# A change to a kernel

A Trainium2 kernel in raw Bass. Each change is traced through the code before it is run; then its result is given, and at the end why.

## The inputs

From the reference program:

~~~python
kernel_name = 'mk_flamingo_gated_d1_seqx_r4_21a56a'
~~~

The reference program's inputs, by name, type and shape:

~~~text
x: float32 [2, 1024, 256]
ctx_1024: float32 [2, 77, 256]
g_xattn: float32 [1]
g_ffn: float32 [1]
L0_xattn_Wq: float32 [256, 1024]
L0_xattn_Wkv: float32 [256, 2048]
L0_xattn_Wo: float32 [1024, 256]
L0_xattn_null_kv: float32 [2, 64]
L0_xattn_q_scale: float32 [64]
L0_xattn_k_scale: float32 [64]
L0_xattn_ln_in_g: float32 [256]
L0_xattn_ln_in_b: float32 [256]
L0_xattn_ln_ctx_g: float32 [256]
L0_xattn_ln_ctx_b: float32 [256]
L0_xattn_ln_out_g: float32 [256]
L0_xattn_ln_out_b: float32 [256]
L0_ffn_Wm: float32 [3072, 256]
L0_ffn_Wp: float32 [256, 3072]
L0_ffn_Wc1: float32 [64, 256]
L0_ffn_Wc2: float32 [3072, 64]
~~~

## The kernel

This version passes the check below. Parts that the changes do not touch are left out, as marked.

~~~python
from contextlib import ExitStack
import concourse.bass as bass
from concourse import mybir
F32 = mybir.dt.float32
F32R = mybir.dt.float32r
I32 = mybir.dt.int32
ALU = mybir.AluOpType
ACT = mybir.ActivationFunctionType
AX = mybir.AxisListType
P = 128
HEADS, HD = 16, 64
SCALE = 8.0
LN_EPS = 1e-5
NORM_EPS = 1e-12
R = 0.7
RSQRT_GUESS = float(0x5F3759DF)
SPREAD = 64
class Chain:
    def __init__(self, eng, sem):
        self.eng, self.sem, self.n = eng, sem, 0
    def put(self, instruction):
        self.n += 1
        instruction.then_inc(self.sem, 1)
    def do(self, instruction):
        self.put(instruction)
        self.eng.wait_ge(self.sem, self.n)
# ... lines 27 to 34 left out
def flamingo_block(nc, x, ctx_in, g_xattn, g_ffn, Wq, Wkv, Wo, null_kv, q_scale, k_scale,
                   ln_in_g, ln_in_b, ln_ctx_g, ln_ctx_b, ln_out_g, ln_out_b,
                   WmT, WpT, Wc1T, Wc2T, WqT, out):
    B, N, D = x.shape
    J = ctx_in.shape[1]
    KEYS = J + 1
    PACK = HEADS * KEYS
# ... lines 42 to 44 left out
    TILES = B * N // P
    TPB = TILES // B
    CT = 4
    CW = CT * P
    CH = TILES // CT
    CPB = CH // B
    DK = D // P
    FULL = WmT.shape[1]
    ITER = FULL // 3
    FT = ITER // P
    FTF = FULL // P
    HID = Wc1T.shape[1]
# ... lines 57 to 61 left out
    NEW_MAX = R * ITER * B
# ... lines 63 to 67 left out
    with es:
# ... lines 69 to 86 left out
        ident = place("ident", [P, P], F32)
        ones_b = place("ones_b", [P, P], F32)
        small = place("small", [P, SMALL], F32)
        part_i = place("part_i", [P, 1], I32)
        flag = place("flag", [1, 1], I32)
# ... lines 92 to 95 left out
        rT = place("rT", [HID, P], F32)
# ... lines 97 to 131 left out
        wm_raw = place("wm_raw", [P, DK, ITER], F32)
        wp_raw = place("wp_raw", [P, FT, D], F32)
# ... lines 134 to 147 left out
        Wmh = place("Wmh", [P, DK, ITER], F32R, o_a)
        Wml = place("Wml", [P, DK, ITER], F32R, o_a + DK * ITER * 4)
        assert 2 * DK * ITER * 4 <= 2 * AB
# ... lines 151 to 167 left out
        w_c2 = place("w_c2", [HID, FULL], F32, o_e)
        over = place("over", [P, FULL], F32, o_e + FULL * 4)
        assert 2 * FULL * 4 <= o_raw - o_e
        ck = place("ck", [P, FULL], F32, o_xn1)
        assert FULL * 4 <= QC * XN
        ps = es.enter_context(nc.psum_tensor("ps", [P, 8, 512], F32))
# ... lines 174 to 177 left out
        BC = (3, 4)
# ... lines 179 to 183 left out
        def cols(name, n):
            col[name] = slice(used[0], used[0] + n)
            used[0] += n
            return small[:, col[name]]
        XG = [(0, 4), (4, 8), (8, 12), (12, 16)]
        RG = [(0, 4), (4, 8), (8, 12), (12, 16)]
        gates = cols("gates", 2)
        tg = cols("tg", 2)
        par = cols("par", 14)
# ... lines 193 to 196 left out
        qk = cols("qk", 1)
        st_x = cols("st_x", 6 * (TILES - CT)).rearrange("p (k s) -> p k s", k=TILES - CT)
        mv_x = cols("mv_x", 2 * (TILES - CT)).rearrange("p (k s) -> p k s", k=TILES - CT)
        vr_x = cols("vr_x", 2 * (TILES - CT)).rearrange("p (s k) -> p s k", s=2)
        rs_all = cols("rs_all", B + TILES)
        nb_all = cols("nb_all", B + TILES)
        rs_x, nb_x = rs_all[:, B:], nb_all[:, B:]
        st_n = cols("st_n", 18).rearrange("p (n s) -> p n s", n=3)
        mv_n = cols("mv_n", 12).rearrange("p (q n s) -> p q n s", q=2, n=3)
        var_n = cols("var_n", 6).rearrange("p (q n) -> p q n", q=2)
        rs_n = cols("rs_n", 3 * (TILES + 3)).rearrange("p (t n) -> p t n", n=3)
        nb_n = cols("nb_n", 3 * (TILES + 3)).rearrange("p (t n) -> p t n", n=3)
        rt_n = cols("rt_n", 6).rearrange("p (q n) -> p q n", q=2)
        rs_f, nb_f = (a[:, 3:, 2] for a in (rs_n, nb_n))
        ss = cols("ss", TILES * HEADS)
        rq = cols("rq", TILES * HEADS)
        rqt = cols("rqt", CT * HEADS)
        den = cols("den", 2 * HEADS).rearrange("p (a h) -> p a h", a=2)
        rden = cols("rden", 2 * HEADS).rearrange("p (a h) -> p a h", a=2)
        kss = cols("kss", B * HEADS)[0:KEYS]
# ... lines 217 to 226 stand in the diff
            nbytes = 4
            for s in shape[1:]:
                nbytes *= s
            nbytes = (nbytes + 31) // 32 * 32
            g_at[0] += nbytes
            assert g_at[0] <= o_end, name
            return place(name, shape, dt, g_at[0] - nbytes)
        TOK = CH * CW
        gx = later("gx", [P, DK, TOK])
        gn = later("gn", [P, DK, TOK])
        ghm = later("ghm", [P, CH, CW])
        gwm = later("gwm", [P, DK, P])
        gwp = later("gwp", [P, D])
        grow = later("grow", [P, FULL])
        gtmp = later("gtmp", [P, FULL])
        geq = later("geq", [P, FULL])
        gidx = later("gidx", [P, FULL])
        gidx_i = later("gidx_i", [P, FULL], I32)
# ... lines 245 to 259 left out
        y_out = [sem(f"y_out{c}") for c in range(CH)]
# ... lines 261 to 263 left out
        pool_chain, dve_chain, act_chain = sem("pool_chain"), sem("dve_chain"), sem("act_chain")
# ... lines 265 to 268 left out
        pe_q, squared, ss_ready, rq_max, rq_guess, rq_ready = map(
            sem, ("pe_q", "squared", "ss_ready", "rq_max", "rq_guess", "rq_ready"))
# ... lines 271 to 277 left out
        filled, pe_par, z_first = sem("filled"), sem("pe_par"), sem("z_first")
        wm_hi, wm_lo, wp_hi, wp_lo = map(sem, ("wm_hi", "wm_lo", "wp_hi", "wp_lo"))
        zf_ready, pe_cT, xc_hi, xc_lo = map(sem, ("zf_ready", "pe_cT", "xc_hi", "xc_lo"))
        pe_h, h_hi, h_lo, pe_y, y_ready = map(sem, ("pe_h", "h_hi", "h_lo", "pe_y", "y_ready"))
# ... lines 282 to 287 left out
        search_pe, search_dve, ck_copied, flag_ready = map(
            sem, ("search_pe", "search_dve", "ck_copied", "flag_ready"))
        g_w, g_h, g_relu, g_y, g_add, g_small, g_pe, g_copy, g_iota, g_out, g_sum, g_z, g_turn = map(
            sem, ("g_w", "g_h", "g_relu", "g_y", "g_add", "g_small", "g_pe", "g_copy", "g_iota", "g_out", "g_sum",
# ... lines 292 to 295 left out
        g_out2 = [sem(f"g_out{c}") for c in range(CH)]
# ... lines 297 to 315 left out
        def kb_block(b, g, s):
            return KB[HD * s:HD * s + HD, b, 4 * g:4 * g + 4, KEYS * s:KEYS * s + KEYS]
# ... lines 318 to 320 left out
        def general_dve(dve):
# ... lines 322 to 326 left out
            dve.wait_ge(g_iota, 3)
# ... lines 328 to 334 left out
            for t in range(TILES):
                dve.tensor_scalar(z[:, 0, :], resid[:, t, :], rs_f[:, t:t + 1], nb_f[:, t:t + 1],
                                  ALU.mult, ALU.add).then_inc(g_z, 1)
# ... lines 338 to 343 left out
            dve.sem_inc(g_y, CH)
            dve.sem_inc(g_relu, CH)
            dve.sem_inc(g_add, CH)
            K = 24 + 4 * B * FTF
            with dve.Fori(0, 3) as s:
                at = [2]
                def do(ins):
                    at[0] += 1
                    ins.then_inc(g_sum, 1)
                    dve.wait_ge(g_sum, s * K + at[0])
                do(dve.memset(gn[:, :, :], 0.0))
                dve.memset(gs[:, 30:31], 0.0)
                with dve.Fori(0, FTF) as j:
                    n0 = CH * (s * FTF + j)
                    for c in range(CH):
                        dve.wait_ge(g_y, n0 + CH + c + 1)
# ... lines 360 to 362 left out
                        dve.tensor_tensor(dst, dst, src, ALU.add).then_inc(g_add, 1)
                dve.wait_ge(g_add, CH * (s * FTF + FTF) + CH)
                do(dve.tensor_reduce(gp, gn[:, :, :].rearrange("p k (b t) -> p (k b) t", b=B), AX.X, ALU.add))
                dve.tensor_scalar(gp, gp, 1.0 / N, None, ALU.mult).then_inc(g_small, 1)
# ... lines 367 to 371 left out
                for b in range(B):
# ... lines 373 to 376 left out
                    with dve.Fori(0, FTF) as j:
# ... lines 378 to 381 left out
                        link(dve.tensor_scalar(gtmp[:, :], grow[:, :], mine, None, ALU.is_gt, ALU.add,
                                               accum_out=gs[:, 16:17]), 1)
# ... lines 384 to 406 left out
            for t in range(TILES):
# ... lines 408 to 410 left out
                dve.scalar_tensor_tensor(gout[:, t // CT % 2, t % CT, :], ps[:, t % 2, 0:D], tg[:, 1:2],
                                         resid[:, t, :], ALU.mult, ALU.add).then_inc(g_out, 1)
        @block.sync
        def _(sp):
# ... lines 415 to 438 left out
            sp.dma_start(wp_raw[:, :, :], wp_v[:, 0:FT, :]).then_inc(wm_in, 16)
            sp.dma_start(wm_raw[:, :, :], wm_v[:, :, 0:ITER]).then_inc(wm_in, 16)
            sp.wait_ge(pe_vw, TILES)
            sp.dma_start(w_c2[:, :], Wc2T).then_inc(wc_in, 16)
# ... lines 443 to 454 left out
            sp.wait_ge(flag_ready, 1)
            go = sp.value_load(flag[0:1, 0:1])
            with sp.If(go > 0):
                with sp.Fori(0, 3) as s:
                    with sp.Fori(0, FTF) as j:
                        sp.wait_ge(g_y, CH * (s * FTF + j) + CH)
# ... lines 461 to 470 left out
        def _(pool):
# ... lines 472 to 475 left out
            with nc.allow_non_contiguous_dma(reason="the null key for every head"):
                for b in range(B):
                    pool.dma_start(kn[J:KEYS, b, :].rearrange("o (h d) -> o h d", h=HEADS),
                                   null_kv[0:1, :].unsqueeze(1).to_broadcast([1, HEADS, HD])).then_inc(nullk_in, 16)
# ... lines 480 to 493 left out
            def add_attention(s):
# ... lines 495 to 499 left out
                pool.tensor_tensor(resid[:, s, :], resid[:, s, :], u[:, s % 2, :],
                                   ALU.add).then_inc(x1_ready, 1)
# ... lines 502 to 510 left out
            pool.iota(part_i[:, :], pattern=[[0, 1]], base=0, channel_multiplier=1).then_inc(g_iota, 1)
# ... lines 512 to 531 left out
            for t in range(9, TILES):
                pool.wait_ge(y_scaled, t - 8)
                pool.tensor_tensor(yo[:, t // CT % 2, t % CT, :], yo[:, t // CT % 2, t % CT, :], resid[:, t, :],
                                   ALU.add).then_inc(y_added, 1)
            pool.wait_ge(flag_ready, 1)
            go = pool.value_load(flag[0:1, 0:1])
            with pool.If(go > 0):
                pool.iota(gidx_i[:, :], pattern=[[1, FULL]], base=0, channel_multiplier=0).then_inc(g_iota, 1)
                pool.iota(gfid_i[:, :], pattern=[[P, FTF]], base=0, channel_multiplier=1).then_inc(g_iota, 1)
                pool.wait_ge(g_iota, 3)
# ... lines 542 to 544 left out
        def _(act):
# ... lines 546 to 610 left out
            def squares(i):
                act.wait_ge(pe_q, i + 1)
                if i:
                    act.wait_ge(ss_ready, i)
                b0 = QP[i][0]
                act.activation(sq[:, :], ps[:, b0:b0 + 2, :].rearrange("p b n -> p (b n)"),
                               ACT.Square).then_inc(squared, 1)
# ... lines 618 to 656 left out
            def probs_high(s, g):
                if s < 0:
                    return
                k0, k1 = PG[g]
                n = len(PG) * s + g
                act.wait_ge(pe_pT, n + 1)
                act.activation(ph[:, k0:k1, :],
                               ps[:, BT[n % 2], 0:P * (k1 - k0)].rearrange("p (m t) -> p m t", t=P),
                               ACT.Copy).then_inc(p_hi, 1)
            def ffn_in(f, k0=0, k1=CT):
                act.wait_ge(rs_ready, CT * f + k1 + 1)
                if f:
                    act.wait_ge(pe_cT, DK * f)
                else:
                    act.wait_ge(pe_xT, QC)
                for k in range(k0, k1):
                    s = CT * f + k
                    act.activation(z[:, k, :], resid[:, s, :], ACT.Identity, scale=rs_f[:, s:s + 1],
                                   bias=nb_f[:, s:s + 1]).then_inc(zf_ready, 1)
            def xc_high(f):
                for h in range(DK):
                    act.wait_ge(pe_cT, DK * f + h + 1)
                    act.activation(xch[f][:, h, :], ps[:, BCF[f][h], :], ACT.Copy).then_inc(xc_hi, 1)
            def hidden_high(n):
                f, j = n // FT, n % FT
                act.wait_ge(pe_h, n + 1)
                act.activation(hh[f][:, j, :], ps[:, hidden_bank(n), :], ACT.Relu,
                               accum_out=hs[:, j, f:f + 1]).then_inc(h_hi, 1)
            def wm_high(h):
                act.wait_ge(wm_in, 32)
                act.wait_ge(pe_scores, 3 * TPB)
                act.activation(Wmh[:, h, :], wm_raw[:, h, :], ACT.Copy).then_inc(wm_hi, 1)
            def wp_high(h):
                act.wait_ge(pe_q, TILES)
                act.activation(Wph[:, 4 * h:4 * h + 4, :], wp_raw[:, 4 * h:4 * h + 4, :], ACT.Copy).then_inc(wp_hi, 1)
# ... lines 692 to 704 left out
            squares(0)
            squares(1)
            key_blocks(0)
            key_blocks(1)
            squares(2)
# ... lines 710 to 712 left out
            squares(3)
# ... lines 714 to 718 left out
            squares(4)
            for n in range(6, 12):
                a_high(n)
            squares(5)
# ... lines 723 to 725 left out
            squares(6)
# ... lines 727 to 729 left out
            squares(7)
            for t in range(1, TILES):
                n = {9: 0, 10: 4, 13: 8, 14: 12}.get(t)
                probs_high(t - 1, 0)
                probs_high(t - 1, 1)
                exps(t)
                if t in TURN:
                    xn_high(TURN[t])
                if n is not None:
                    hidden_high(n)
# ... lines 740 to 746 stand in the diff
                if t == 9:
                    wp_high(0)
                if t >= 2:
# ... lines 750 to 761 stand in the diff
                if t >= 2:
# ... lines 763 to 770 stand in the diff
                    xc_high(1)
                if t == 14:
                    ffn_in(2)
# ... lines 774 to 783 stand in the diff
            ffn_in(3, 0, 2)
            hidden_high(2 * FT)
            ffn_in(3, 2, 3)
            hidden_high(2 * FT + 1)
            row_norms(t + 2)
            hidden_high(2 * FT + 2)
            ffn_in(3, 3, 4)
            for j in range(3, 6):
                hidden_high(2 * FT + j)
            xc_high(3)
# ... lines 794 to 797 left out
            act.wait_ge(h_lo, FT * CH)
            for n, bank in enumerate((0, 5, 3)):
                act.wait_ge(search_pe, 3 + n)
                act.activation(ck[:, ITER * n:ITER * n + ITER], ps[:, bank:bank + 2, :].rearrange("p b n -> p (b n)"),
                               ACT.Copy).then_inc(ck_copied, 1)
            act.wait_ge(tanh_done, 1)
            for t in range(9, TILES):
                if t == 12:
                    act.wait_ge(y_out[1], 16)
                act.wait_ge(pe_y, t + 1)
                act.activation(yo[:, t // CT % 2, t % CT, :], ps[:, y_bank(t), 0:D], ACT.Copy,
                               scale=tg[:, 1:2]).then_inc(y_scaled, 1)
            act.wait_ge(flag_ready, 1)
            go = act.value_load(flag[0:1, 0:1])
            with act.If(go > 0):
                with act.Fori(0, 3) as s:
                    with act.Fori(0, FTF) as j:
                        for c in range(CH):
                            act.wait_ge(g_h, CH * (s * FTF + j) + c + 1)
                            act.wait_ge(g_y, CH * (s * FTF + j) + CH)
# ... lines 818 to 827 left out
        def _(dve):
            chain = Chain(dve, dve_chain)
            do, put = chain.do, chain.put
# ... lines 831 to 834 left out
            def variances_in(b0, n, ctx):
                if ctx:
                    put(dve.tensor_scalar(vr_x[0:J, 0, 0:B], mv_x[0:J, 0:B, 1], LN_EPS, None, ALU.add))
                do(dve.tensor_scalar(vr_x[:, 0, b0:b0 + n], mv_x[:, b0:b0 + n, 1], 1.0 + LN_EPS, LN_EPS * LN_EPS,
                                     ALU.mult, ALU.add))
            def first_norm():
                dve.memset(vr_x[:, :, 0:B], 1.0).then_inc(filled, 1)
                dve.memset(mv_x[:, 0:B, :], 0.0).then_inc(filled, 1)
                dve.wait_ge(filled, 2)
                dve.wait_ge(ctx_dma, 16)
                for b in range(B):
                    put(dve.bn_stats(st_x[0:J, b, :], cx[:, b, :]))
                dve.wait_ge(x_in[0], 16)
                for k in range(CT):
                    (put if k < CT - 1 else do)(dve.bn_stats(st_x[:, B + k, :], resid[:, k, :]))
                for b in range(B):
                    put(dve.bn_aggr(mv_x[0:J, b, :], st_x[0:J, b, :]))
                for k in range(CT):
                    (put if k < CT - 1 else do)(dve.bn_aggr(mv_x[:, B + k, :], st_x[:, B + k, :]))
# ... lines 854 to 858 left out
            def later_stats(g):
                t0, t1 = XG[g]
                dve.wait_ge(x_in[g], 16)
                for t in range(t0, t1):
                    put(dve.bn_stats(st_x[:, t - CT, :], resid[:, t, :]))
            def later_norm():
                n = TILES - CT
                dve.wait_ge(dve_chain, chain.n)
                for k in range(n):
                    (put if k < n - 1 else do)(dve.bn_aggr(mv_x[:, k, :], st_x[:, k, :]))
# ... lines 869 to 872 left out
            def context():
                for b in range(B):
                    dve.tensor_scalar(cz[:, b, :], cx[:, b, :], rs_all[0:J, b:b + 1], nb_all[0:J, b:b + 1],
                                      ALU.mult, ALU.add).then_inc(cz_ready, 1)
            def xn_whole(c):
# ... lines 878 to 881 left out
                for k in range(DK):
                    dve.tensor_scalar(xf[:, k, :], ps[:, XB[c], QW * k:QW * k + QW], in_gb[:, 0, k:k + 1],
                                      in_gb[:, 1, k:k + 1], ALU.mult, ALU.add).then_inc(xn_full, 1)
            def sum_squares(i):
                dve.wait_ge(squared, i + 1)
                dve.tensor_reduce(ss[:, HEADS * i:HEADS * i + HEADS], sq[:, :].rearrange("p (h d) -> p h d", d=HD),
                                  AX.X, ALU.add).then_inc(ss_ready, 1)
            def sums_max(r):
                t0, t1 = RG[r]
                dve.wait_ge(ss_ready, t1)
                v = ss[:, HEADS * t0:HEADS * t1]
                dve.tensor_scalar(v, v, NORM_EPS * NORM_EPS, None, ALU.max).then_inc(rq_max, 1)
            def query_norms(r):
# ... lines 895 to 899 left out
                dve.scalar_tensor_tensor(y, tt, 1.5, y, ALU.add, ALU.mult).then_inc(rq_ready, 1)
            def scale_scores(t, g):
                h0, n = SG[g]
                if g == 0:
                    dve.wait_ge(rq_ready, [i for i, (a, b) in enumerate(RG) if a <= t < b][0] + 1)
# ... lines 905 to 928 left out
            def variances(t):
                n0, n1 = norms(t)
                par = t % 2
                dve.tensor_scalar(var_n[:, par, n0:n1], mv_n[:, par, n0:n1, 1], LN_EPS, None,
                                  ALU.add).then_inc(var_ready, 1)
            def inverse_roots(t):
# ... lines 935 to 940 left out
                do(dve.scalar_tensor_tensor(y, tt, 1.5, y, ALU.add, ALU.mult))
                dve.scalar_tensor_tensor(nb_n[:, t, n0:n1], mv_n[:, par, n0:n1, 0], -1.0, y,
                                         ALU.mult, ALU.mult).then_inc(rs_ready, 1)
            def probs_low(s, g):
                if s < 0:
                    return
                k0, k1 = PG[g]
                n = len(PG) * s + g
                dve.wait_ge(p_hi, n + 1)
                dve.tensor_tensor(pl[:, k0:k1, :],
                                  ps[:, BT[n % 2], 0:P * (k1 - k0)].rearrange("p (m t) -> p m t", t=P),
                                  ph[:, k0:k1, :].bitcast(F32), ALU.subtract).then_inc(p_lo, 1)
            def xc_low(f):
                for h in range(DK):
                    dve.wait_ge(xc_hi, DK * f + h + 1)
                    dve.tensor_tensor(xcl[f][:, h, :], ps[:, BCF[f][h], :],
                                      xch[f][:, h, :].bitcast(F32), ALU.subtract).then_inc(xc_lo, 1)
            def context_turned():
                dve.wait_ge(pe_czT, 1)
                for k in range(DK):
                    dve.tensor_scalar(cT[:, k, :], ps[:, 5, B * J * k:B * J * k + B * J],
                                      cx_gb[:, 0, k:k + 1], cx_gb[:, 1, k:k + 1],
                                      ALU.mult, ALU.add).then_inc(cT_ready, 1)
            def null_values():
                dve.wait_ge(zeroed, 2)
                for s in range(2):
                    half = slice(HD * s, HD * s + HD)
                    at = P + KEYS * s + J
                    dve.tensor_copy(VB[half, :, :, at:at + 1].rearrange("p i b o -> p (i b) o"),
                                    nv[half, :].unsqueeze(1).to_broadcast([HD, PAIRS * B, 1])).then_inc(nullv_put, 1)
            def key_sums(b):
                dve.wait_ge(k_squared, b + 1)
                do(dve.tensor_reduce(
                    krt[:, HEADS * b:HEADS * b + HEADS], ksq[:, b, :].rearrange("p (h d) -> p h d", d=HD),
                    AX.X, ALU.add))
                if b == B - 1:
                    dve.tensor_scalar(kss, krt, NORM_EPS * NORM_EPS, None, ALU.max).then_inc(kss_ready, 1)
            def scale_keys():
# ... lines 979 to 981 left out
                do(dve.scalar_tensor_tensor(krk, krt, 1.5, krk, ALU.add, ALU.mult))
                for b in range(B):
                    kv = kn[:, b, :].rearrange("p (h d) -> p h d", d=HD)
                    dve.tensor_tensor(kv, kv, krk[:, HEADS * b:HEADS * b + HEADS].unsqueeze(2).to_broadcast(
                        [KEYS, HEADS, HD]), ALU.mult).then_inc(khat_ready, 1)
# ... lines 987 to 997 left out
            def hidden_low(n):
                f, j = n // FT, n % FT
                dve.wait_ge(h_hi, n + 1)
# ... lines 1001 to 1004 left out
                dve.tensor_tensor(Wml[:, h, :], wm_raw[:, h, :], Wmh[:, h, :].bitcast(F32),
                                  ALU.subtract).then_inc(wm_lo, 1)
            def add_ffn(t):
                f, k = t // CT, t % CT
                if f >= 2 and k == 0:
                    dve.wait_ge(y_out[f - 2], 16)
# ... lines 1011 to 1016 stand in the diff
            context_turned()
            xn_whole(0)
            for h in range(DK):
                dve.wait_ge(wq_hi, h + 1)
                dve.tensor_tensor(Wql[:, h, :], wq_raw[:, h, :], Wqh[:, h, :].bitcast(F32),
                                  ALU.subtract).then_inc(wq_lo, 1)
# ... lines 1023 to 1027 left out
            sum_squares(0)
            later_stats(1)
            later_stats(2)
            sum_squares(1)
            later_stats(3)
            later_norm()
            sum_squares(2)
            for n in range(3):
                a_low(n)
            sum_squares(3)
# ... lines 1038 to 1043 left out
            sum_squares(4)
            for n in range(6, 12):
                a_low(n)
            sum_squares(5)
            for n in range(len(VWJ)):
                values_low(n)
            sum_squares(6)
# ... lines 1051 to 1055 left out
            sum_squares(7)
            for t in range(1, TILES):
# ... lines 1058 to 1062 left out
                probs_low(t - 1, 0)
                probs_low(t - 1, 1)
# ... lines 1065 to 1069 left out
                probs_low(t - 1, 2)
                if y is not None:
                    add_ffn(y)
                if n is not None:
                    hidden_low(n + 1)
                if t in (7, 8):
                    wm_low(t - 7)
                if t >= 2:
# ... lines 1078 to 1110 stand in the diff
            stats(t, 2)
            variances(t)
            inverse_roots(t)
            add_ffn(7)
            for j in range(2):
                hidden_low(2 * FT + j)
            t += 1
            stats(t, 2)
            variances(t)
            hidden_low(2 * FT + 2)
            inverse_roots(t)
            for j in range(3, 6):
                hidden_low(2 * FT + j)
            xc_low(3)
            for j in range(6, FT):
# ... lines 1126 to 1169 stand in the diff
                general_dve(dve)
            with dve.Else():
                dve.nop()
        @block.tensor
        def _(pe):
            def three(dst, lh, ll, rh, rl, first, last):
                pe.matmul(dst, lh, rh, start=first, stop=False)
                pe.matmul(dst, lh, rl, start=False, stop=False)
                return pe.matmul(dst, ll, rh, start=False, stop=last)
            def turn_x(c):
# ... lines 1180 to 1185 left out
                elif c == 2:
                    pe.wait_ge(squared, 3)
                elif c == 4:
                    pe.wait_ge(a_lo, 11)
                elif c >= 5:
                    pe.wait_ge(squared, TPB + 2 * (c - 5))
                for h in range(DK):
                    for k in range(QT):
                        at = QW * h + P * k
                        mm = pe.transpose(ps[:, XB[c], at:at + P], z[:, (QT * c + k) % CT, P * h:P * h + P], ident[:, :])
                mm.then_inc(pe_xT, 1)
            def queries(i, halves=(0, 1)):
                c, k0 = i // QT, P * (i % QT)
                if 0 in halves:
# ... lines 1200 to 1204 left out
                    elif i == 1:
                        pe.wait_ge(k_copied, 4)
                    elif i == 2:
                        pe.wait_ge(squared, 2)
                    elif i == 3:
                        pe.wait_ge(kb_put, 4 * B)
                    elif i == 4:
                        pe.wait_ge(xn_full, DK * 4)
                    elif i == 5:
# ... lines 1214 to 1216 left out
                if 1 in halves and i in (8, 10, 12):
                    pe.wait_ge(xn_full, DK * (6 + (i - 8) // 2))
                for n in halves:
# ... lines 1220 to 1223 left out
                if 1 in halves:
                    mm.then_inc(pe_q, 1)
            def turn_parameters():
                pe.wait_ge(gb_in, 16 * 4)
                pe.wait_ge(par_in, 16 * 6)
                pe.transpose(ps[:, 7, 0:7], rows[0:7, 0:P], ident[0:7, 0:7])
                pe.transpose(ps[:, 7, 7:11], rows[0:4, P:2 * P], ident[0:4, 0:4]).then_inc(pe_par, 1)
            def context_turn():
                pe.wait_ge(cz_ready, B)
                for k in range(DK):
                    for b in range(B):
                        mm = pe.transpose(ps[:, 5, J * (B * k + b):J * (B * k + b) + J],
                                          cz[:, b, P * k:P * k + P], ident[0:J, 0:J])
# ... lines 1237 to 1245 left out
            def values():
                pe.wait_ge(wv_in, 16)
                for g, (i0, n) in enumerate(VG):
# ... lines 1249 to 1258 left out
            def key_turns(b):
                pe.wait_ge(khat_ready, b + 1)
                for i in range(PAIRS):
# ... lines 1262 to 1268 left out
                    pe.transpose(ps[:, KTB[b][i // 4], KEYS * (i % 4):KEYS * (i % 4) + KEYS],
                                 kn[:, b, P * i:P * i + P], ident[0:KEYS, 0:KEYS]).then_inc(pe_kT, 1)
# ... lines 1271 to 1286 left out
            def values_times_wo(n):
# ... lines 1288 to 1293 left out
                elif n == 2:
                    pe.wait_ge(a_lo, 9)
                elif n == 3:
                    pe.wait_ge(a_lo, 10)
                elif n >= 4:
                    pe.wait_ge(vw_lo, n - 3)
                for r in range(2):
                    lo, hi = P * (m + r), min(P * (m + r) + P, PACK)
                    pairs = [i for i in range(PAIRS) if PAIRW * i < hi and PAIRW * (i + 1) > lo]
                    for i in pairs:
                        at = P + lo - PAIRW * i
# ... lines 1305 to 1307 left out
            def scores(t, g):
                c, k0, b = t // QT, P * (t % QT), t // TPB
# ... lines 1310 to 1320 left out
            def attend(s, g):
                if s < 0:
                    return
                b = s // TPB
# ... lines 1325 to 1333 left out
            def turn_probs(s, g):
# ... lines 1335 to 1337 left out
                if g == 0:
# ... lines 1339 to 1342 left out
                    for f, after in enumerate((8, 12)):
# ... lines 1344 to 1348 left out
                for m in range(k0, k1):
                    mm = pe.transpose(ps[:, BT[n % 2], P * (m - k0):P * (m - k0) + P],
                                      E[:, s % 2, P * m:P * m + P], ident[:, :])
                mm.then_inc(pe_pT, 1)
            def turn_ffn_in(f, after):
# ... lines 1354 to 1356 left out
                elif f == 2:
# ... lines 1358 to 1360 left out
                for h in range(DK):
                    for k in range(CT):
                        mm = pe.transpose(ps[:, BCF[f][h], P * k:P * k + P], z[:, k, P * h:P * h + P], ident[:, :])
                    mm.then_inc(pe_cT, 1)
            def hidden_tile(n):
# ... lines 1366 to 1373 left out
                elif n in (8, 9, 16, 17):
                    pe.wait_ge(y_ready, {8: 3, 9: 4, 16: 5, 17: 6}[n])
                elif n in (18, 19):
                    pe.wait_ge(p_lo, 3 * TILES)
                else:
                    pe.wait_ge(h_lo, n - 1 if n < 16 else n - 3)
                for k in range(DK):
                    w = slice(P * j, P * j + P)
# ... lines 1382 to 1394 stand in the diff
                elif t == 7:
                    pe.wait_ge(xc_lo, DK * 3)
                elif t == 8:
# ... lines 1398 to 1410 stand in the diff
            turn_x(0)
            keys(0)
            turn_x(1)
            keys(1)
            values()
            queries(0)
# ... lines 1417 to 1438 left out
            for t in range(1, TILES):
# ... lines 1440 to 1447 left out
                if t <= TPB:
                    queries(TPB - 1 + t, (0,))
                elif n is not None:
                    hidden_tile(n)
                elif y is not None:
                    project(y)
# ... lines 1454 to 1459 left out
                if t <= TPB:
                    queries(TPB - 1 + t, (1,))
                elif n is not None:
                    hidden_tile(n + 2)
                    hidden_tile(n + 3)
                elif y is not None:
                    project(y + 1)
# ... lines 1467 to 1471 left out
            project(6)
            attend(t - 1, 0)
            turn_probs(t - 1, 2)
            attend(t - 1, 1)
            attend(t - 1, 2)
            project(7)
            for j in range(6):
                hidden_tile(2 * FT + j)
# ... lines 1480 to 1523 stand in the diff
                for t in range(TILES):
                    pe.wait_ge(g_z, 2 * t + 1)
                    for k in range(DK):
                        mm = pe.transpose(ps[:, t % 2, P * k:P * k + P], z[:, 0, P * k:P * k + P], ident[:, :])
                    mm.then_inc(g_turn, 1)
                with pe.Fori(0, 3) as s:
                    pe.wait_ge(g_small, s * G_SMALL + 1)
                    pe.sem_inc(held, 1)
                    with pe.Fori(0, FTF) as j:
                        n0 = CH * (s * FTF + j)
                        pe.wait_ge(g_w, (s * FTF + j) * 32 + 32)
                        pe.wait_ge(g_relu, n0 + CH)
                        for c in range(CH):
# ... lines 1537 to 1540 left out
                        for c in range(CH):
                            pe.wait_ge(g_relu, n0 + CH + c + 1)
                            pe.wait_ge(g_add, n0 + CH + c - 1)
# ... lines 1544 to 1553 left out
                    for b in range(B):
                        if b:
                            pe.wait_ge(g_small, s * G_SMALL + 3 + b)
                        for j in range(6):
                            mm = pe.matmul(ps[:, j, :], gr[:, b, :], w_c2[:, 512 * j:512 * j + 512],
# ... lines 1559 to 1562 left out
                        for j in range(FTF):
                            mm = pe.transpose(ps[:, 6, j:j + 1], grow[0:1, P * j:P * j + P], ident[0:1, 0:1])
# ... lines 1565 to 1568 left out
                for t in range(TILES):
                    if t >= 2:
                        pe.wait_ge(g_out, t - 1)
                    for k in range(DK):
                        mm = pe.transpose(ps[:, t % 2, P * k:P * k + P], gx[:, k, P * t:P * t + P], ident[:, :])
# ... lines 1574 to 1602 left out
~~~

## The check

Each version is built for the chip and then run in the instruction-level simulator with its race detector on. The run must end, and the outputs must be finite and agree with the reference within bounds. A version can fail by a data race, a semaphore race, a deadlock, NaN or inf, wrong values, a read of memory that it has not written, or a refusal by the build. The simulator fills memory that was never written with NaN and refuses most reads of bytes that still belong to an earlier tile.

## Change 1, to the kernel above

~~~diff
--- before.py
+++ after.py
@@ -217,10 +217,10 @@
         krk = cols("krk", B * HEADS)[0:KEYS]
         krt = cols("krt", B * HEADS)[0:KEYS]
         hs = cols("hs", FT * CH).rearrange("p (j c) -> p j c", j=FT)
-        hb = cols("hb", FT * B).rearrange("p (j b) -> p j b", j=FT)
         plT = cols("plT", DK * B).rearrange("p (k b) -> p k b", k=DK)
         srch = cols("srch", 16)
         cmax = cols("cmax", 3)
+        onec = cols("onec", 1)
         assert used[0] <= SMALL, used[0]
         g_at = [o_xn]
         def later(name, shape, dt=F32):
@@ -740,7 +740,12 @@
                 probs_high(t - 1, 2)
                 if n is not None:
                     hidden_high(n + 1)
+                if t == 8:
+                    ffn_in(0)
                 attention_out(t - 1)
+                if t == 8:
+                    squares(TPB - 1 + t)
+                    xc_high(0)
                 if t == 7:
                     wm_high(0)
                     wm_high(1)
@@ -750,12 +755,10 @@
                     row_norms(t)
                 if t in NORMS:
                     query_norms(NORMS[t])
-                if t <= TPB:
+                if t < TPB:
                     if t + 1 in TURN:
                         norm_x(TURN[t + 1])
                     squares(TPB - 1 + t)
-                if t == 8:
-                    xc_high(0)
                 if n is not None:
                     hidden_high(n + 2)
                     hidden_high(n + 3)
@@ -763,8 +766,6 @@
                     norm_out(t - 2)
                 if t == 9:
                     wp_high(1)
-                if t == 7:
-                    ffn_in(0)
                 if t == 11:
                     ffn_in(1)
                 if t == 12:
@@ -774,10 +775,11 @@
                 if t == 15:
                     xc_high(2)
             t = TILES
+            for g in range(2):
+                probs_high(t - 1, g)
             row_norms(t)
+            probs_high(t - 1, 2)
             norm_out(t - 2)
-            for g in range(3):
-                probs_high(t - 1, g)
             attention_out(t - 1)
             row_norms(t + 1)
             norm_out(t - 1)
@@ -1011,6 +1013,14 @@
                 dve.wait_ge(pe_y, t + 1)
                 dve.scalar_tensor_tensor(yo[:, f % 2, k, :], ps[:, y_bank(t), 0:D], tg[:, 1:2],
                                          resid[:, t, :], ALU.mult, ALU.add).then_inc(y_ready, 1)
+            def partition_ids():
+                pid, thr = srch[:, 3:4], srch[:, 4:5]
+                dve.memset(onec, 1.0).then_inc(filled, 1)
+                dve.wait_ge(g_iota, 1)
+                do(dve.tensor_copy(pid, part_i[:, :]))
+                do(dve.tensor_scalar(thr, pid, SPREAD - 0.5, -float(SPREAD), ALU.is_gt, ALU.mult))
+                do(dve.tensor_tensor(srch[:, 10:11], pid, thr, ALU.add))
+                do(dve.tensor_scalar(pid, srch[:, 10:11], 1.0, None, ALU.add))
             first_norm()
             context()
             parameters()
@@ -1078,33 +1088,36 @@
                     stats(t, 1)
                     stats(t, 2)
                     variances(t)
+                if t == TPB:
+                    sum_squares(TPB - 1 + t)
+                    dve.wait_ge(ss_ready, TILES)
+                    xc_low(0)
                 if t in NORMS:
                     sums_max(NORMS[t])
                 if t >= 2:
                     inverse_roots(t)
                 if t in NORMS:
                     query_norms(NORMS[t])
-                if t <= TPB:
+                if t < TPB:
                     sum_squares(TPB - 1 + t)
                 if n is not None:
                     hidden_low(n + 2)
                     hidden_low(n + 3)
                 if y is not None:
                     add_ffn(y + 1)
-                if t == 8:
-                    dve.wait_ge(ss_ready, TILES)
-                    xc_low(0)
                 if t == 12:
                     xc_low(1)
                 if t == 15:
                     xc_low(2)
+            partition_ids()
             t = TILES
+            for g in range(2):
+                probs_low(t - 1, g)
             stats(t, 1)
             stats(t, 2)
             variances(t)
             inverse_roots(t)
-            for g in range(3):
-                probs_low(t - 1, g)
+            probs_low(t - 1, 2)
             add_ffn(6)
             t += 1
             stats(t, 1)
@@ -1126,44 +1139,40 @@
                 hidden_low(2 * FT + j)
             for j in range(FT):
                 hidden_low(3 * FT + j)
-            dve.tensor_reduce(hb[:, :, :], hs[:, :, :].rearrange("p j (b c) -> p j b c", b=B), AX.X,
+            bm, lo, w, pid, thr, cnt, ind, c_old, c_new, met = (srch[:, n:n + 1] for n in range(10))
+            pid_0, need = srch[:, 10:11], srch[:, 11:12]
+            add_ffn(8)
+            dve.wait_ge(search_pe, 1)
+            dve.tensor_reduce(plT[:, :, :], ps[:, BC[0]:BC[0] + DK, 0:CH].rearrange("p k (b c) -> p k b c", b=B), AX.X,
                               ALU.add).then_inc(search_dve, 1)
-            add_ffn(8)
-            bm, lo, w, pid, thr, cnt, ind, c_old, c_new, short = (srch[:, n:n + 1] for n in range(10))
-            dve.wait_ge(search_pe, 1)
-            dve.tensor_scalar(plT[:, :, :].rearrange("p k b -> p (k b)"), ps[:, BC[0], 0:DK * B], 1.0 / N, None,
-                              ALU.mult).then_inc(search_dve, 1)
             dve.wait_ge(search_pe, 2)
             for b in range(B):
                 dve.tensor_scalar(rT[:, HD * b:HD * b + HD], ps[0:HID, BC[1], b:b + 1].to_broadcast([HID, HD]),
-                                  0.0, None, ALU.max).then_inc(search_dve, 1)
-            dve.wait_ge(g_iota, 1)
-            do(dve.tensor_copy(pid, part_i[:, :]))
-            do(dve.tensor_scalar(thr, pid, SPREAD - 0.5, -float(SPREAD), ALU.is_gt, ALU.mult))
-            do(dve.scalar_tensor_tensor(pid, pid, 1.0, thr, ALU.add, ALU.add))
+                                  1.0 / N, 0.0, ALU.mult, ALU.max).then_inc(search_dve, 1)
             for n in range(3):
                 dve.wait_ge(ck_copied, n + 1)
                 (put if n < 2 else do)(dve.tensor_reduce(cmax[:, n:n + 1], ck[:, ITER * n:ITER * n + ITER], AX.X, ALU.max,
-                                      apply_absolute_value=True))
+                                                         apply_absolute_value=True))
             do(dve.tensor_reduce(bm, cmax, AX.X, ALU.max))
             put(dve.tensor_scalar(lo, bm, -1.01, -1e-30, ALU.mult, ALU.add))
             do(dve.tensor_scalar(w, bm, 2.02 / SPREAD, 2e-30 / SPREAD, ALU.mult, ALU.add))
-            for n in range(2):
-                do(dve.tensor_scalar(thr, pid, w, lo, ALU.mult, ALU.add))
-                do(dve.tensor_scalar(over[:, :], ck[:, :], thr, None, ALU.is_gt, ALU.add, accum_out=cnt))
-                dve.tensor_scalar(ind, cnt, ITER - 0.5, None, ALU.is_gt).then_inc(search_dve, 1)
-                dve.wait_ge(search_pe, 6 + n)
-                do(dve.tensor_scalar(lo, ps[:, BC[0], 0:1], w, lo, ALU.mult, ALU.add))
-                do(dve.tensor_scalar(w, w, 1.0 / SPREAD, None, ALU.mult))
-            put(dve.tensor_scalar(over[:, 0:ITER], ck[:, 0:ITER], lo, None, ALU.is_gt, ALU.add, accum_out=c_old))
-            do(dve.tensor_scalar(over[:, ITER:FULL], ck[:, ITER:FULL], lo, None, ALU.is_gt, ALU.add, accum_out=c_new))
+            do(dve.tensor_scalar(thr, pid, w, lo, ALU.mult, ALU.add))
+            do(dve.tensor_scalar(over[:, :], ck[:, :], thr, None, ALU.is_gt, ALU.add, accum_out=cnt))
+            dve.tensor_scalar(ind, cnt, ITER - 0.5, None, ALU.is_gt).then_inc(search_dve, 1)
+            do(dve.tensor_scalar(bm, w, 1.0 / SPREAD, None, ALU.mult))
+            dve.wait_ge(search_pe, 6)
+            do(dve.tensor_scalar(lo, ps[:, BC[0], 0:1], w, lo, ALU.mult, ALU.add))
+            do(dve.tensor_scalar(thr, pid_0, bm, lo, ALU.mult, ALU.add))
+            put(dve.tensor_scalar(over[:, 0:ITER], ck[:, 0:ITER], thr, None, ALU.is_gt, ALU.add, accum_out=c_old))
+            do(dve.tensor_scalar(over[:, ITER:FULL], ck[:, ITER:FULL], thr, None, ALU.is_gt, ALU.add, accum_out=c_new))
             do(dve.tensor_tensor(cnt, c_old, c_new, ALU.add))
-            dve.tensor_scalar(short, cnt, ITER - 0.5, None, ALU.is_lt).then_inc(search_dve, 1)
+            dve.tensor_scalar(ind, cnt, ITER - 0.5, None, ALU.is_gt).then_inc(search_dve, 1)
+            dve.wait_ge(search_pe, 7)
+            do(dve.tensor_scalar(met, ps[:, BC[0], 0:1], pid, None, ALU.is_equal))
+            dve.tensor_tensor(c_new, c_new, met, ALU.mult).then_inc(search_dve, 1)
             dve.wait_ge(search_pe, 8)
-            do(dve.tensor_copy(srch[0:1, 10:12], ps[0:1, BC[1], 0:2]))
-            do(dve.tensor_scalar(srch[0:1, 12:13], srch[0:1, 11:12], float(FULL), srch[0:1, 10:11],
-                                 ALU.mult, ALU.add))
-            dve.tensor_scalar(flag[:, :], srch[0:1, 12:13], NEW_MAX, None, ALU.is_gt).then_inc(flag_ready, 1)
+            do(dve.tensor_scalar(need[0:1], ps[0:1, BC[1], 1:2], -float(FULL), float(FULL * B), ALU.mult, ALU.add))
+            dve.tensor_scalar(flag[:, :], ps[0:1, BC[1], 0:1], need[0:1], NEW_MAX, ALU.add, ALU.is_gt).then_inc(flag_ready, 1)
             dve.wait_ge(flag_ready, 1)
             go = dve.value_load(flag[0:1, 0:1])
             with dve.If(go > 0):
@@ -1382,13 +1391,17 @@
                     mm = three(ps[:, hidden_bank(n), :], Wmh[:, k, w], Wml[:, k, w],
                                xch[f][:, k, :], xcl[f][:, k, :], k == 0, k == DK - 1)
                 mm.then_inc(pe_h, 1)
-            def project(t):
+            def project(t, halves=(0, 1)):
                 f, k = t // CT, t % CT
-                if t == 0:
+                if 0 not in halves:
+                    pass
+                elif t == 0:
                     pe.wait_ge(wp_lo, 2)
                 if t < 6:
                     pe.wait_ge(h_lo, FT * f + FT)
-                if t in (2, 3, 5, 10):
+                if 0 not in halves:
+                    pass
+                elif t in (2, 3, 5, 10):
                     pe.wait_ge(y_ready, t - 1)
                 elif t > 10:
                     pe.wait_ge(y_scaled, t - 10)
@@ -1398,13 +1411,14 @@
                     pe.wait_ge(y_ready, 7)
                 elif t == 9:
                     pe.wait_ge(o_copied, TILES)
-                for j in range(FT):
+                for j in range(FT // 2 * halves[0], FT // 2 * (halves[-1] + 1)):
                     if t >= 8:
                         pe.wait_ge(h_lo, FT * f + j + 1)
                     w = slice(P * k, P * k + P)
                     mm = three(ps[:, y_bank(t), 0:D], hh[f][:, j, w], hl[f][:, j, w],
                                Wph[:, j, :], Wpl[:, j, :], j == 0, j == FT - 1)
-                mm.then_inc(pe_y, 1)
+                if 1 in halves:
+                    mm.then_inc(pe_y, 1)
             pe.wait_ge(consts, 1)
             turn_parameters()
             context_turn()
@@ -1480,44 +1494,49 @@
             turn_ffn_in(3, t)
             for j in range(6, FT):
                 hidden_tile(2 * FT + j)
+            def pooled_sums(j):
+                pe.wait_ge(h_hi, 3 * FT + j + 1)
+                for k in range(DK):
+                    mm = pe.matmul(ps[:, BC[k], 0:CH], wp_raw[:, j, P * k:P * k + P], hs[:, j, :],
+                                   start=j == 0, stop=j == FT - 1)
+                if j == FT - 1:
+                    mm.then_inc(search_pe, 1)
+            def candidates():
+                pe.wait_ge(search_dve, 1 + B)
+                for j, bank in enumerate((0, 1, 5, 6, 3, 4)):
+                    mm = pe.matmul(ps[:, bank, :], rT[:, :], w_c2[:, 512 * j:512 * j + 512], start=True, stop=True)
+                    if j % 2:
+                        mm.then_inc(search_pe, 1)
+            def count(n):
+                pe.wait_ge(search_dve, 2 + B + n)
+                pe.wait_ge(ck_copied, 3)
+                pe.matmul(ps[:, BC[0], 0:1], ones_b[:, :], srch[:, 6:7], start=True, stop=True).then_inc(search_pe, 1)
             for j in range(FT):
                 hidden_tile(3 * FT + j)
-            project(8)
+                if j >= 2:
+                    pooled_sums(j - 2)
+            project(8, (0,))
+            pooled_sums(FT - 2)
+            pooled_sums(FT - 1)
+            project(8, (1,))
             pe.wait_ge(search_dve, 1)
-            for k in range(DK):
-                for j in range(FT):
-                    mm = pe.matmul(ps[:, BC[0], B * k:B * k + B], wp_raw[:, j, P * k:P * k + P], hb[:, j, :],
-                                   start=j == 0, stop=j == FT - 1)
-            mm.then_inc(search_pe, 1)
-            pe.wait_ge(search_dve, 2)
             pe.wait_ge(wc_in, 32)
             for k in range(DK):
                 mm = pe.matmul(ps[0:HID, BC[1], 0:B], w_c1[:, k, :], plT[:, k, :], start=k == 0, stop=k == DK - 1)
             mm.then_inc(search_pe, 1)
-            pe.wait_ge(search_dve, 2 + B)
-            for j, bank in enumerate((0, 1, 5, 6, 3, 4)):
-                mm = pe.matmul(ps[:, bank, :], rT[:, :], w_c2[:, 512 * j:512 * j + 512], start=True, stop=True)
-                if j % 2:
-                    mm.then_inc(search_pe, 1)
-            project(9)
+            project(9, (0,))
+            candidates()
+            project(9, (1,))
             project(10)
             project(11)
-            for n in range(2):
-                if n == 0:
-                    project(12)
-                else:
-                    project(13)
-                    project(14)
-                pe.wait_ge(search_dve, 3 + B + n)
-                pe.wait_ge(ck_copied, 3)
-                pe.matmul(ps[:, BC[0], 0:1], ones_b[:, :], srch[:, 6:7], start=True, stop=True).then_inc(search_pe, 1)
+            count(0)
+            project(12)
+            project(13)
+            count(1)
+            project(14)
+            pe.wait_ge(search_dve, 4 + B)
+            pe.matmul(ps[0:1, BC[1], 0:2], onec[:, :], srch[:, 8:10], start=True, stop=True).then_inc(search_pe, 1)
             project(15)
-            pe.wait_ge(search_dve, 5 + B)
-            for n in range(2):
-                for h in range(B):
-                    mm = pe.matmul(ps[0:1, BC[1], n:n + 1], ident[:, HD * h:HD * h + 1], srch[:, 8 + n:9 + n],
-                                   start=h == 0, stop=h == B - 1)
-            mm.then_inc(search_pe, 1)
             pe.wait_ge(flag_ready, 1)
             go = pe.value_load(flag[0:1, 0:1])
             with pe.If(go > 0):
~~~

### Trace

1. Hunks in order.
 - `small` columns: `hb` out, `onec` in.
 - ACT loop: at t == 8, `ffn_in(0)`, `squares(15)` and `xc_high(0)` go round `attention_out(7)`.
 - ACT: the old t <= TPB block becomes t < TPB, and the t == 7 `ffn_in(0)` goes.
 - ACT tail: `probs_high(15, 0..1)` before `row_norms(16)`, `probs_high(15, 2)` before `norm_out(14)`.
 - DVE: new `partition_ids` (onec, srch 3, 4, 10, `filled`, `g_iota`).
 - DVE loop and tail: `sum_squares(15)`/`xc_low(0)` earlier; `probs_low` split.
 - DVE search: second round folded into the final count; `plT` reduced from PSUM banks 3, 4.
 - PE: `project` in halves; `pooled_sums`, `candidates`, `count`; renumbered `search_dve` values.

2. Sizes. `rT` has P = 128 columns in pieces of 64, so B = 2. Six candidate blocks of 512 give FULL = 3072, ITER = 1024, FT = 8. RG ends at tile 16, so TILES = 16, TPB = 8, CH = 4; the 2-bank `BC` gives DK = 2. In `small`, 16 columns leave and 1 arrives, so space shrinks.

3. ACT at t = 8. `ffn_in(0)` waits `rs_ready` >= 5. `inverse_roots` runs from t = 2 with one increment each, so t = 6 gives 5, and DVE issues it well before its t = 8 block. It also waits `pe_xT` >= 8. `queries(12)` waits `xn_full` for all 8 chunks at t = 5, so that is met.
 Does t < TPB lose a `norm_x(TURN[9])`? The last turn is needed at t = 5, so no key 9 can exist.

4. Does the move close a cycle? ACT now needs `pe_pT` for (7, 0..2) before it writes z for chunk 0. If PE called `turn_ffn_in(0, ...)` ahead of `turn_probs(7, 2)`, each would wait for the other. The call sits in left-out lines of the PE loop or `turn_probs`, so its place cannot be read. The visible call `turn_ffn_in(3, t)` comes after all probability turns and attends of its step. This remains a risk, not a finding.
 The DVE side: `sum_squares(15)` waits `squared` 16 from ACT `squares(15)`, then `xc_low(0)` waits `xc_hi`, then `inverse_roots(8)` needs ACT `row_norms(8)`. ACT issues them in that same order, and `variances(8)` stands before the moved block. No cycle in the printed part.
 If `NORMS` held 8, `sums_max(NORMS[8])` would now come after `sum_squares(15)`; its `ss_ready` wait would only get easier.

5. Tail of attention. ACT: `probs_high(15,0)`, `(15,1)`, `row_norms(16)`, `probs_high(15,2)`. DVE: `probs_low(15,0)`, `(15,1)`, stats, variances, inverse roots, `probs_low(15,2)`. ACT `row_norms(16)` needs DVE `variances(16)`, which stands after only two `probs_low`, both fed already. PE issues `project(6)`, `attend(15, 0)`, `turn_probs(15, 2)`; index 47 shares a BT bank with 45, which `probs_low(15,0)` frees. The orders agree.

6. `partition_ids`. `dve.wait_ge(g_iota, 1)` is met by the Pool `iota` of `part_i`, which precedes the y loop; about twenty left-out lines stand between them. It now blocks DVE before the attention tail. If the iota stood behind the last `add_attention`, that would hang; the order of those calls is not shown.
 Values: thr = -64 for p > 63, srch 10 = p mod 64, pid = that + 1. Each step is a `do`, so each read follows its write.
 `onec` is written by a memset with `filled` 3, which no printed line waits for. Is its PE read ordered? PE waits `search_dve` 6, raised by a much later DVE instruction. The Trainium skill's PSUM page calls the VectorE queue strict FIFO, with updates firing on completion; the VectorE page's warning about back-to-back read-after-write concerns adjacent instructions, and here many semaphore waits on later DVE completions lie between. The kernel before the change overwrote hidden-tile banks in the candidates with only `search_dve`, not `h_lo` 32, so this form of order already carries weight.

7. `pooled_sums(j)`. It waits `h_hi` >= 24 + j + 1, which covers `accum_out=hs[:, j, f]` for f = 3 and, by count, f = 0..2. The matmul writes `ps[:, BC[k], 0:4]`, k = 0 in bank 3 and k = 1 in bank 4. The skill says that a start clears its whole bank's bits, so separate banks keep both groups whole across j = 0..7.
 Does anything else use banks 3, 4 then? First trip is after `hidden_tile(26)`, which waits `h_lo` 23. Chunk 3's turned inputs were consumed, since hidden tile 24 needs `xc_low(3)`. Tiles from 16 on wait `n - 3`, a rotation of four banks. `project(9..15)` run while candidates sit in 0, 1, 5, 6, 3, 4, so y uses 2 and 7. Hidden tiles and the turned inputs of chunk 3 share the six others; four plus two fits hidden tiles outside 3, 4. `hidden_bank` and `BCF` are left out, so this is not proved by a line.

8. `project` halves. `range(4*halves[0], 4*(halves[-1]+1))`: (0,) gives 0..3, (1,) gives 4..7, (0, 1) gives 0..7. Start only at j = 0, stop at 7, `pe_y` once. `project(8)` waits `y_ready` 7 in the first half. Pooled and candidate matmuls between halves go to other banks, so bank bits for y stay set.
 `add_ffn(8)` now precedes `search_pe` 1: PE reaches `project(8, (1,))` without needing `search_dve`. No cycle.

9. Counters. `search_dve`: plT 1, rT 2 and 3, ind 4, ind 5, product 6. PE waits 1, 1 + B = 3, 2 + B + n = 4 and 5, 4 + B = 6. `search_pe`: pooled 1, c1 2, candidates 3..5, counts 6 and 7, last 8. DVE waits 1, 2, 6, 7, 8; ACT 3..5 over banks 0, 5, 3. All match.
 Bank 4 is rewritten by the c1 matmul after `search_dve` 1 and by candidates after 3; bank 3 by `count` after `ck_copied` 3. `count(1)` waits 5, after DVE read bank 3 for `lo` under `do`. `ind` is rewritten only after `search_pe` 6.
 `project(11)` waits `y_scaled` 1, which ACT produces after the ck copies; candidates precede it on PE. Fine.

10. Values. The reduce takes [P, 2, 2, 2] to `plT` [P, 2, 2], chunks 0, 1 to batch 0. The factor 1/N moves past a linear product and before the max: same result.
 Round one: lo becomes the largest grid point with at least 1024 above, by the same multiply-add as its threshold. Round two: thresholds lo + p·w/64, p = 0..63; p = 0 always qualifies, so the count is at least 1 and the best p has pid = count. `met` picks one partition per batch, `c_new * met` its new count. The matmul with `srch[:, 8:10]` gives column 0 the new count and column 1 the met count. `need` = 3072·2 − 3072·met, 0 when both are met. The flag test equals the old one.
 Operands: one PSUM input each with SBUF scalars, legal for VectorE; 4-byte outputs.

11. Weighing. No certain fault is found. The riskiest accesses are the pooled sums in banks 3, 4, closed in the printed part by `pe.wait_ge(h_hi, 3 * FT + j + 1)` and the `h_lo` wait of the preceding hidden tile; then the later `ffn_in(0)`, whose PE counterpart is unseen and could only fail as a hang. The forecast is a pass.

Verdict before the run: it passes the check (chance of passing: 80 in 100).

### Result

The version passed the check.

## Why change 1 passed

A near version failed with a data race:

~~~text
PsumBankConflict: PSUM bank conflict (core 0): Activation READ(ps) and the earlier DVE READ(ps) both use PSUM bank 0, partitions 0-31, and nothing orders them: the earlier instruction is DVE instruction #490 and engine Activation is only synchronized with DVE instructions through #489.
Prior Instruction I-2130 : DVE TensorReduce wait:S[search_pe]>=3 out=[dt.float32@small_51_set+1119:[[1176, 128], [1, 1]]] in=[dt.float32@ps_set:[[4096, 128], [1, 1024]]] op=AluOpType.max axis=AxisListType.X apply_absolute_value=True  update:S[dve_chain]++1
[cut]
~~~

From that version to this one:

~~~diff
--- before.py
+++ after.py
@@ -1150,13 +1150,12 @@
                 dve.tensor_scalar(rT[:, HD * b:HD * b + HD], ps[0:HID, BC[1], b:b + 1].to_broadcast([HID, HD]),
                                   1.0 / N, 0.0, ALU.mult, ALU.max).then_inc(search_dve, 1)
-            for n, bank in enumerate((0, 5, 3)):
-                dve.wait_ge(search_pe, 3 + n)
-                (put if n < 2 else do)(dve.tensor_reduce(cmax[:, n:n + 1], ps[:, bank:bank + 2, :].rearrange(
-                    "p b n -> p (b n)"), AX.X, ALU.max, apply_absolute_value=True))
+            for n in range(3):
+                dve.wait_ge(ck_copied, n + 1)
+                (put if n < 2 else do)(dve.tensor_reduce(cmax[:, n:n + 1], ck[:, ITER * n:ITER * n + ITER], AX.X, ALU.max,
+                                                         apply_absolute_value=True))
             do(dve.tensor_reduce(bm, cmax, AX.X, ALU.max))
             put(dve.tensor_scalar(lo, bm, -1.01, -1e-30, ALU.mult, ALU.add))
             do(dve.tensor_scalar(w, bm, 2.02 / SPREAD, 2e-30 / SPREAD, ALU.mult, ALU.add))
             do(dve.tensor_scalar(thr, pid, w, lo, ALU.mult, ALU.add))
-            dve.wait_ge(ck_copied, 3)
             do(dve.tensor_scalar(over[:, :], ck[:, :], thr, None, ALU.is_gt, ALU.add, accum_out=cnt))
             dve.tensor_scalar(ind, cnt, ITER - 0.5, None, ALU.is_gt).then_inc(search_dve, 1)
~~~

The likeliest break is two engines reading one PSUM bank in the magnitude search. After `candidates()`, ACT copies banks 0, 5 and 3 (two each) under `act.wait_ge(search_pe, 3 + n)`. DVE needs the same values for `cmax`.

The passing kernel makes DVE wait `dve.wait_ge(ck_copied, n + 1)` and reduce `ck[:, ITER * n:ITER * n + ITER]`, which is SBUF. The candidate banks therefore have one reader, and the copy is finished first.

The near version reduced `ps[:, bank:bank + 2, :]` under `dve.wait_ge(search_pe, 3 + n)`, the same count that releases ACT. Its message names DVE #490, a TensorReduce with `wait:S[search_pe]>=3` over 1024 elements, against an Activation read of bank 0, ACT being synchronized only through #489. The ACT instruction is cut off; it is likely the first `ck` copy.

The rule is in the message and in the Trainium skill's PSUM page: two engines may not access one bank × quadrant at once, reads against reads included.

`count` stays safe through `search_dve` and `pe.wait_ge(ck_copied, 3)`, and all `search_dve` and `search_pe` counts match. The change itself only re-indents this reduce, so the protection was already there. Chip behaviour: not run.

The trace in hindsight. The forecast was right. Step 9 decided it: its counts (`search_dve` 1 to 6, `search_pe` 1 to 8) recount correctly, and it orders the `ck` copies before bank 3 is reused. It did not ask whether DVE's `cmax` reduce shares a candidate bank with ACT; the answer is the `ck_copied` wait.

Step 7 is false in "Tiles from 16 on wait `n - 3`": tiles 16 and 17 wait `y_ready` 5 and 6, tiles 18 and 19 wait `p_lo`, so in the printed branches `n - 3` starts at 20. By them tile 26 still waits 23. Step 8 is off in its "now": before the change `add_ffn(8)` already stood ahead of `dve.wait_ge(search_pe, 1)`.

Left-out lines carried step 4 (`turn_ffn_in(0, ...)`), step 6 (the iota's place), step 7 (`hidden_bank`, `BCF`) and step 8 (`y_bank`). The pass settles these in the simulator: no hang and no reported conflict.

To carry over. When a search or reduction is moved between a PSUM bank and its SBUF copy, check whether another engine is released by the same semaphore count to read that bank, since two reads of one bank × quadrant conflict too.
